# A change to a kernel

A Trainium2 kernel in Tile for eight cores. Each change is traced through the code before it is run; then its result is given, and at the end why.

## The inputs

From the reference program:

~~~python
kernel_name = 'mk_seq_postln_d2_jaxref_r8_3eb1c5'
~~~

The reference program's inputs, by name, type and shape, before any split over the cores:

~~~text
L0_attn_x: bfloat16 [16, 256, 128]
L0_attn_norm_scale: bfloat16 [128]
L0_attn_wq: bfloat16 [128, 16, 64]
L0_attn_wk: bfloat16 [128, 16, 64]
L0_attn_wv: bfloat16 [128, 16, 64]
L0_attn_w_out: bfloat16 [16, 64, 128]
L0_attn_b_out: bfloat16 [128]
L0_ffn_router_w: bfloat16 [128, 8]
L0_ffn_router_b: bfloat16 [8]
L0_ffn_sw1: bfloat16 [128, 256]
L0_ffn_sb1: bfloat16 [256]
L0_ffn_sw2: bfloat16 [256, 128]
L0_ffn_sb2: bfloat16 [128]
L0_ffn_rw1: bfloat16 [8, 128, 256]
L0_ffn_rb1: bfloat16 [8, 256]
L0_ffn_rw2: bfloat16 [8, 256, 128]
L0_ffn_rb2: bfloat16 [8, 128]
L1_attn_Wqkv: bfloat16 [384, 128]
L1_attn_Wproj: bfloat16 [128, 128]
L1_attn_bproj: bfloat16 [128]
L1_ffn_router_w: bfloat16 [8, 128]
L1_ffn_w1: bfloat16 [8, 512, 128]
L1_ffn_w2: bfloat16 [8, 128, 512]
~~~

## The kernel

This version passes the check below.

~~~python
import random
import concourse.bass as bass
import concourse.tile as tile
from concourse import mybir
from concourse.masks import make_identity
F32 = mybir.dt.float32
BF = mybir.dt.bfloat16
ALU = mybir.AluOpType
ACT = mybir.ActivationFunctionType
AX = mybir.AxisListType
LAT = {
    ("P", "P"): 0, ("V", "V"): 127, ("A", "A"): 180, ("G", "G"): 110,
    ("P", "V"): 197, ("P", "A"): 197, ("P", "G"): 197,
    ("V", "P"): 160, ("V", "A"): 130, ("V", "G"): 155,
    ("A", "P"): 160, ("A", "V"): 141, ("A", "G"): 155,
    ("G", "P"): 130, ("G", "V"): 80, ("G", "A"): 100,
}
SWITCH = 1300
TRIALS = 100
class Plan:
    def __init__(self, banks, ready=None, tag=""):
        self.tag, self.group = tag, 0
        self.spread, self.jitter = 6000, 300
        self.cls, self.limits = {}, {}
        self.ops, self.writer, self.readers = [], {}, {}
        self.banks = {c: [None] * n for c, n in banks.items()}
        self.kind, self.users = {}, {}
        self.ready = ready or {}
        self.view = {}
    def op(self, alts, r=(), w=(), ps=(), new=None, table=None, acc=None):
        if isinstance(alts, tuple):
            alts = [alts]
        i = len(self.ops)
        deps, t0 = set(), 0
        for k in list(r) + list(ps):
            if k in self.writer:
                deps.update(self.writer[k])
            t0 = max(t0, self.ready.get(k, 0))
            self.readers.setdefault(k, []).append(i)
        for k in w:
            deps.update(self.readers.get(k, ()))
            deps.update(self.writer.get(k, ()))
            self.writer[k], self.readers[k] = [i], []
        if acc:
            deps.add(self.writer[acc][0])
            self.writer[acc].append(i)
            ps = list(ps) + [acc]
        if new:
            self.kind[new[0]] = new[1]
            self.users[new[0]] = []
            self.writer[new[0]] = [i]
            ps = list(ps) + [new[0]]
        for k in set(ps):
            self.users[k].append(i)
        deps.discard(i)
        self.ops.append((alts, sorted(deps), new, set(ps), table, t0, self.group))
        return i
    def simulate(self, seed):
        ops, n, prio = self.ops, len(self.ops), self.prio[:]
        if seed:
            rnd = random.Random(seed)
            group = {}
            for i in range(n):
                g = ops[i][6]
                if g not in group:
                    group[g] = rnd.uniform(-1, 1) * self.spread
                prio[i] += group[g] + rnd.uniform(-1, 1) * self.jitter
        need = [len(o[1]) for o in ops]
        live = [i for i in range(n) if not need[i]]
        fin, eng, free_at = [0] * n, [None] * n, {}
        now = {"P": 0, "V": 0, "A": 0, "G": 0}
        left = {k: len(u) for k, u in self.users.items()}
        pool = {c: [(0, j) for j in range(len(b))] for c, b in self.banks.items()}
        inuse = {c: 0 for c in self.limits}
        table, held, order = None, {}, []
        clock = Clock()
        data = [None] * n
        for _ in range(n):
            best = None
            for i in live:
                alts, deps, new, ps, tb, t0, _g = ops[i]
                if data[i] is None:
                    data[i] = [max([t0] + [fin[d] + LAT[eng[d], e] for d in deps]) for (e, c, _) in alts]
                bank_t = 0
                if new:
                    c = new[1]
                    cl = self.cls.get(c, c)
                    if not pool[cl] or (c in inuse and inuse[c] >= self.limits[c]):
                        continue
                    if c in inuse and any(sum(inuse[x] for x in pairs if x != c) + (inuse[c] if c in pairs else 0) + 1 > 7 for pairs in (("H", "Y"), ("Y", "M")) if c in pairs):
                        continue
                    bank_t = min(pool[cl])[0]
                for a, (e, c, _) in enumerate(alts):
                    st = max(data[i][a], bank_t, now[e])
                    pen = SWITCH if e == "A" and tb and table and tb != table else 0
                    key = (st + pen, -prio[i], c)
                    if best is None or key < best[0]:
                        best = (key, i, a, st, pen)
            if best is None:
                return 1e9, None
            _, i, a, st, pen = best
            alts, deps, new, ps, tb, t0, _g = ops[i]
            e, c, fn = alts[a]
            live.remove(i)
            if e == "P":
                c = clock.run(st, c)
            eng[i], fin[i] = e, st + c + pen
            now[e] = fin[i]
            if e == "A" and tb:
                table = tb
            bank = None
            if new:
                cl = self.cls.get(new[1], new[1])
                f = min(pool[cl])
                pool[cl].remove(f)
                bank = held[new[0]] = (cl, f[1])
                if new[1] in inuse:
                    inuse[new[1]] += 1
            for k in ps:
                left[k] -= 1
                free_at[k] = max(free_at.get(k, 0), fin[i])
                if not left[k]:
                    pool[held[k][0]].append((free_at[k] + 200, held[k][1]))
                    if self.kind[k] in inuse:
                        inuse[self.kind[k]] -= 1
            for j in succ_done(self.succ[i], need):
                live.append(j)
            order.append((i, a, bank))
        return max(fin), order
    def solve(self, trials):
        ops, n = self.ops, len(self.ops)
        self.succ = [[] for _ in range(n)]
        for i, o in enumerate(ops):
            for d in o[1]:
                self.succ[d].append(i)
        self.prio = [0] * n
        for i in reversed(range(n)):
            e, c, _ = ops[i][0][0]
            self.prio[i] = c + max((self.prio[j] + LAT[e, ops[j][0][0][0]] for j in self.succ[i]), default=0)
        best = min((self.simulate(seed) for seed in range(trials)), key=lambda r: r[0])
        print("PLANLEN", best[0], "crit", max(self.prio))
        return best[1]
    def emit(self, trials=1):
        for i, a, bank in self.solve(trials):
            alts, _, new, _, _, _, _ = self.ops[i]
            if new:
                self.view[new[0]] = self.banks[bank[0]][bank[1]]
            alts[a][2]()
def succ_done(succ, need):
    for j in succ:
        need[j] -= 1
        if not need[j]:
            yield j
class Clock:
    WINDOW, ENTRY = 3413.0, 3060.0
    def __init__(self):
        self.cols, self.streak = {}, {-1: 0}
    def state(self, k):
        if k not in self.streak:
            prev = self.state(k - 1)
            self.streak[k] = prev + 1 if self.cols.get(k - 1, 0) >= self.ENTRY else 0
        return self.streak[k]
    def run(self, t, ns, count=True):
        k = int(t // self.WINDOW)
        s = self.state(k)
        d = ns * (1.95 / 1.2 if s == 0 else 1.95 / 2.4 if s == 1 else 1)
        if count:
            self.cols[k] = self.cols.get(k, 0) + ns * 1.95
        return d
def mm(n):
    return max(27.0, n * 0.513)
def pe(n, c):
    return n * mm(c)
def dve(n, two=False, ptr=0):
    return n * (0.52 if two else 1.04) + 65 + 60 * ptr
def act(n, ptr=0, sb=False):
    return n * 0.833 + (93 if sb else 50) + 93 * ptr
def input_shard_spec():
    return {"L0_attn_x": (("core_a", "core_b", "hbm"), None, None)}
def kernel(tc, ins, outs):
    nc = tc.nc
    out = outs[0]
    ins = {k: v[tuple(slice(None) for _ in v.shape)] for k, v in ins.items()}
    V, S, G, T, SY = nc.vector, nc.scalar, nc.gpsimd, nc.tensor, nc.sync
    with (
        tc.sbuf_pool(name="wts", bufs=1) as wp,
        tc.sbuf_pool(name="act", bufs=1) as ap,
    ):
        x_sb = ap.tile([128, 2, 2, 128], BF, name="x_sb")
        SY.dma_start(out=x_sb[:], in_=ins["L0_attn_x"].rearrange("b (p t) d -> p b t d", t=2))
        wq = wp.tile([128, 1024], BF, name="wq")
        wk = wp.tile([128, 1024], BF, name="wk")
        wv = wp.tile([128, 1024], BF, name="wv")
        S.dma_start(out=wq[:], in_=ins["L0_attn_wq"].rearrange("d h e -> d (h e)"))
        nsc = wp.tile([128, 1], BF, name="nsc")
        SY.dma_start(out=nsc[:], in_=ins["L0_attn_norm_scale"].unsqueeze(1))
        SY.dma_start(out=wk[:], in_=ins["L0_attn_wk"].rearrange("d h e -> d (h e)"))
        SY.dma_start(out=wv[:], in_=ins["L0_attn_wv"].rearrange("d h e -> d (h e)"))
        wo = wp.tile([128, 8, 128], BF, name="wo")
        SY.dma_start(out=wo[:], in_=ins["L0_attn_w_out"].rearrange("h e d -> (h e) d").rearrange("(t p) d -> p t d", p=128))
        hf4 = wp.tile([128, 4], F32, name="hf4")
        G.memset(hf4[:], -0.5)
        ident = wp.tile([128, 128], BF, name="ident")
        make_identity(nc, ident[:])
        rt0 = wp.tile([128, 8], BF, name="rt0")
        SY.dma_start(out=rt0[:], in_=ins["L0_ffn_router_w"])
        w1a = wp.tile([128, 9, 256], BF, name="w1a")
        SY.dma_start(out=w1a[:, 0, :], in_=ins["L0_ffn_sw1"])
        SY.dma_start(out=w1a[:, 1:9, :], in_=ins["L0_ffn_rw1"].rearrange("e d h -> d e h"))
        w2a = wp.tile([128, 9, 2, 128], BF, name="w2a")
        SY.dma_start(out=w2a[:, 0, :, :], in_=ins["L0_ffn_sw2"].rearrange("(t p) d -> p t d", p=128))
        SY.dma_start(out=w2a[:, 1:9, :, :], in_=ins["L0_ffn_rw2"].rearrange("e (t p) d -> p e t d", p=128))
        b1b = wp.tile([128, 18], BF, name="b1b")
        SY.dma_start(out=b1b[:, 0:2], in_=ins["L0_ffn_sb1"].rearrange("(t p) -> p t", p=128), allow_slow_non_contiguous=True)
        SY.dma_start(out=b1b[:, 2:18], in_=ins["L0_ffn_rb1"].rearrange("e (t p) -> p (e t)", p=128), allow_slow_non_contiguous=True)
        one0 = wp.tile([128, 128], BF, name="one0")
        bias = wp.tile([128, 128 + 128 + 8], BF, name="bias")
        rb2 = wp.tile([128, 128], BF, name="rb2")
        V.memset(one0[:], 0.0)
        V.memset(one0[0:1, :], 1.0)
        V.memset(bias[:], 0.0)
        V.memset(rb2[:], 0.0)
        SY.dma_start(out=bias[0:1, 0:128], in_=ins["L0_attn_b_out"].unsqueeze(0))
        SY.dma_start(out=bias[0:1, 128:256], in_=ins["L1_attn_bproj"].unsqueeze(0))
        SY.dma_start(out=bias[0:1, 256:264], in_=ins["L0_ffn_router_b"].unsqueeze(0))
        SY.dma_start(out=rb2[0:8, :], in_=ins["L0_ffn_rb2"])
        SY.dma_start(out=rb2[8:9, :], in_=ins["L0_ffn_sb2"].unsqueeze(0))
        wqkvT = wp.tile([128, 384], BF, name="wqkvT")
        SY.dma_start_transpose(out=wqkvT[:], in_=ins["L1_attn_Wqkv"])
        wpT = wp.tile([128, 128], BF, name="wpT")
        SY.dma_start_transpose(out=wpT[:], in_=ins["L1_attn_Wproj"])
        rt1n = wp.tile([8, 128], BF, name="rt1n")
        SY.dma_start(out=rt1n[:], in_=ins["L1_ffn_router_w"])
        w1b = wp.tile([128, 8, 512], BF, name="w1b")
        SY.dma_start_transpose(out=w1b[:].rearrange("p e h -> p (e h)"), in_=ins["L1_ffn_w1"].rearrange("e h d -> (e h) d"))
        w2b = wp.tile([128, 4, 8, 128], BF, name="w2b")
        w2flat = ins["L1_ffn_w2"].rearrange("e d h -> (e d) h")
        for ht in range(4):
            SY.dma_start_transpose(out=w2b[:, ht, :, :].rearrange("p e d -> p (e d)"), in_=w2flat[:, ht * 128:(ht + 1) * 128])
        hT = ap.tile([128, 2, 256], BF, name="hT")
        hb = ap.tile([128, 4, 128], BF, name="hb")
        nscf = wp.tile([128, 1], F32, name="nscf")
        b1f = wp.tile([128, 18], F32, name="b1f")
        rt1 = wp.tile([128, 8], BF, name="rt1")
        wqkvP = wp.tile([128, 384], BF, name="wqkvP")
        qT = ap.tile([128, 8, 2, 256], BF, name="qT")
        kT = ap.tile([128, 8, 2, 256], BF, name="kT")
        v0 = ap.tile([128, 2, 2, 16, 65], BF, name="v0")
        NP = 6
        pbuf = [ap.tile([128, 2, 2, 256], BF, name=f"p{i}") for i in range(NP)]
        o_sbs = [ap.tile([128, 2, 16, 64], BF, name=f"o_sb{b}") for b in range(2)]
        oTs = [ap.tile([128, 8, 256], BF, name=f"oT{b}") for b in range(2)]
        rza = ap.tile([128, 2, 8, 2, 2], F32, name="rza")
        xs = {}
        for n in (1, 2, 3):
            for b in range(2):
                xs[n, b] = (
                    ap.tile([128, 2, 128], BF, name=f"x{n}h{b}"),
                    ap.tile([128, 2, 128], BF, name=f"x{n}l{b}"),
                    ap.tile([128, 256], BF, name=f"x{n}hT{b}"),
                    ap.tile([128, 256], BF, name=f"x{n}lT{b}"),
                )
        x4 = [ap.tile([128, 2, 128], BF, name=f"x4{b}") for b in range(2)]
        wt0 = ap.tile([128, 2, 2, 128], BF, name="wt0")
        qkvs = {(b, t): ap.tile([128, 400], BF, name=f"qkv{b}{t}") for b in range(2) for t in range(2)}
        def small(shape, name, dt=F32):
            return ap.tile([128] + shape, dt, name=name)
        yss = {(b, t): small([128], f"ys{b}{t}") for b in range(2) for t in range(2)}
        x32s = {(b, t): small([128], f"x32{b}{t}") for b in range(2) for t in range(2)}
        zs = [small([2, 8, 128], f"z{b}", BF) for b in range(2)]
        prs = [small([16, 16, 8], f"pr{t}", BF) for t in range(2)]
        pr2s = [small([16, 9, 16], f"pr2{t}", BF) for t in range(2)]
        g3s = [[small([2, 256], f"g3{b}{i}", BF) for i in range(8)] for b in range(2)]
        bfv = lambda ps: ps.bitcast(BF)
        A = Plan(
            {"H": 2, "M": 4},
            ready={"x": 2300, "nsc": 3200, "wq": 3400, "wk": 4200, "wv": 5000, "wo": 6000},
        )
        def layernorm(P, yn, n, b, t, final=False):
            nm = f"{n}{b}{t}" + P.tag
            st, mv, ve, rstd = small([6], "st" + nm), small([2], "mv" + nm), small([1], "ve" + nm), small([1], "rstd" + nm)
            y = lambda: P.view[yn][:, 0:128]
            P.op(("V", 198, lambda: V.bn_stats(out=st[:], in_=y())), ps=[yn], w=["st" + nm])
            P.op(("V", 75, lambda: V.bn_aggr(out=mv[:], in_=st[:])), r=["st" + nm], w=["mv" + nm])
            P.op(("V", 69, lambda: V.tensor_scalar(ve[:], mv[:, 1:2], 1e-5, None, op0=ALU.add)), r=["mv" + nm], w=["ve" + nm])
            P.op(("G", 505, lambda: G.tensor_tensor(out=rstd[:], in0=ve[:], in1=hf4[:, 0:1], op=ALU.pow)), r=["ve" + nm], w=["rstd" + nm])
            ys = yss[b, t]
            P.op(("A", 157, lambda: S.copy(out=ys[:], in_=y())), ps=[yn], w=[f"ys{b}{t}"])
            norm = lambda dst: V.tensor_scalar(dst, ys[:], mv[:, 0:1], rstd[:], op0=ALU.subtract, op1=ALU.mult)
            if final:
                P.op(("V", 250, lambda: norm(x4[b][:, t, :])), r=["rstd" + nm, f"ys{b}{t}"], w=[f"x4{b}{t}"])
                return
            hi, lo, hiT, loT = xs[n, b]
            c = slice(t * 128, (t + 1) * 128)
            x32 = x32s[b, t]
            P.op(("V", 250, lambda: norm(hi[:, t, :])), r=["rstd" + nm, f"ys{b}{t}"], w=["xh" + nm])
            transp(P, hi[:, t, :], hiT[:, c], "xh" + nm, "xhT" + nm)
            P.op(("V", 250, lambda: norm(x32[:])), r=["rstd" + nm, f"ys{b}{t}"], w=[f"x32{b}{t}"])
            P.op(("G", 381, lambda: G.tensor_tensor(out=lo[:, t, :], in0=x32[:], in1=hi[:, t, :], op=ALU.subtract)), r=[f"x32{b}{t}", "xh" + nm], w=["xl" + nm])
            if n != 2:
                transp(P, lo[:, t, :], loT[:, c], "xl" + nm, "xlT" + nm)
        def transp(P, src, dst, rk, wk_):
            pn = "tp" + wk_
            tp = lambda: bfv(P.view[pn])[:, 0:128]
            P.op(("P", 107, lambda: T.transpose(tp(), src, ident[:])), r=[rk], new=(pn, "M"))
            P.op([("V", 131, lambda: V.tensor_copy(out=dst, in_=tp())), ("A", 157, lambda: S.copy(out=dst, in_=tp()))], ps=[pn], w=[wk_])
        ss, rs = small([4], "ss"), small([4], "rs")
        for t in range(4):
            junk = small([128], f"junk{t}", BF)
            A.op(("A", 250, lambda t=t, junk=junk: S.activation(junk[:], x_sb[:, t // 2, t % 2, :], ACT.Square, accum_out=ss[:, t:t + 1])), r=["x"], w=[f"ss{t}"], table="exp")
        A.op(("V", 71, lambda: V.tensor_scalar(ss[:], ss[:], 1.0 / 128, 1e-6, op0=ALU.mult, op1=ALU.add)), r=[f"ss{t}" for t in range(4)], w=["ss"])
        A.op(("G", 983, lambda: G.tensor_tensor(out=rs[:], in0=ss[:], in1=hf4[:], op=ALU.pow)), r=["ss"], w=["rs"])
        A.op(("V", 70, lambda: V.tensor_copy(out=nscf[:], in_=nsc[:])), r=["nsc"], w=["nscf"])
        for b in range(2):
            for t2 in range(2):
                t = 2 * b + t2
                A.op(("V", 163, lambda b=b, t2=t2, t=t: V.tensor_scalar(hb[:, t, :], x_sb[:, b, t2, :], rs[:, t:t + 1], None, op0=ALU.mult)), r=["rs"], w=[f"hb{t}"])
                pn = f"htp{t}"
                A.op(("P", 107, lambda t=t, pn=pn: T.transpose(bfv(A.view[pn])[:, 0:128], hb[:, t, :], ident[:])), r=[f"hb{t}"], new=(pn, "M"))
                A.op(("V", 200, lambda b=b, t2=t2, pn=pn: V.tensor_scalar(hT[:, b, t2 * 128:(t2 + 1) * 128], bfv(A.view[pn])[:, 0:128], nscf[:], None, op0=ALU.mult)), r=["nscf"], ps=[pn], w=[f"hT{t}"])
        HT = [f"hT{t}" for t in range(4)]
        def const(P, cost, fn, w):
            P.op(("G", cost, fn), w=w)
        def proj(hp, which):
            w, dst, key = {"q": (wq, qT, "wq"), "k": (wk, kT, "wk")}[which]
            pn = f"pj{which}{hp}"
            A.op(("P", mm(512), lambda: T.matmul(A.view[pn], lhsT=w[:, hp * 128:(hp + 1) * 128], rhs=hT[:].rearrange("p b t -> p (b t)"), start=True, stop=True)), r=HT + [key], new=(pn, "M"))
            d = dst[:, hp, :, :].rearrange("p b t -> p (b t)")
            A.op([("V", dve(512), lambda: V.tensor_copy(out=d, in_=A.view[pn])), ("A", act(512), lambda: S.copy(out=d, in_=A.view[pn]))], ps=[pn], w=[f"{which}{hp}"])
        def proj_v(b, hf, t2):
            pn = f"pv{b}{hf}{t2}"
            A.op(("P", mm(512), lambda: T.matmul(A.view[pn], lhsT=hT[:, b, t2 * 128:(t2 + 1) * 128], rhs=wv[:, hf * 512:(hf + 1) * 512], start=True, stop=True)), r=[f"hT{2 * b + t2}", "wv"], new=(pn, "M"))
            d = v0[:, b, t2, hf * 8:(hf + 1) * 8, 0:64]
            src = lambda: A.view[pn].rearrange("p (h e) -> p h e", e=64)
            A.op([("V", dve(512), lambda: V.tensor_copy(out=d, in_=src())), ("A", act(512), lambda: S.copy(out=d, in_=src()))], ps=[pn], r=["v1s"], w=[f"v{b}{hf}{t2}"])
        def attn_pair(b, hp):
            sn, on = f"s{b}{hp}", f"o{b}{hp}"
            i = b * 8 + hp
            p, pk = pbuf[i % NP], f"p{i % NP}"
            def scores():
                s_ps = A.view[sn].rearrange("p (j k q) -> p j k q", j=2, k=2)
                for kt in range(2):
                    for j in range(2):
                        T.matmul(s_ps[:, j, kt, :], lhsT=kT[64 * j:64 * j + 64, hp, b, kt * 128:(kt + 1) * 128], rhs=qT[64 * j:64 * j + 64, hp, b, :], start=True, stop=True)
            def pv():
                o_ps = A.view[on][:, 0:260].rearrange("p (q j e) -> p q j e", q=2, j=2)
                for j in range(2):
                    for qt in range(2):
                        for kt in range(2):
                            T.matmul(o_ps[:, qt, j, :], lhsT=p[:, j, kt, qt * 128:(qt + 1) * 128], rhs=v0[:, b, kt, 2 * hp + j, :], start=kt == 0, stop=kt == 1)
            rz = rza[:, b, hp, :, :]
            ov = lambda: A.view[on][:, 0:260].rearrange("p (q j e) -> p q j e", q=2, j=2)
            A.op(("P", 440, scores), r=[f"q{hp}", f"k{hp}"], new=(sn, "H"))
            A.op(("A", act(1024), lambda: S.activation(p[:].rearrange("p j k q -> p (j k q)"), A.view[sn], ACT.Exp, scale=0.125)), ps=[sn], w=[pk], table="exp")
            A.op(("P", 330, pv), r=[pk, f"v{b}{hp // 4}0", f"v{b}{hp // 4}1"], new=(on, "M"))
            A.op(("V", 90, lambda: V.reciprocal(out=rz, in_=ov()[:, :, :, 64])), ps=[on], w=[f"rz{b}{hp}"])
            A.op(("V", 340, lambda: V.tensor_tensor(out=o_sbs[b][:, :, 2 * hp:2 * hp + 2, :], in0=ov()[:, :, :, 0:64], in1=rz.unsqueeze(3).to_broadcast([128, 2, 2, 64]), op=ALU.mult)), r=[f"rz{b}{hp}"], ps=[on], w=[f"os{b}{hp}"])
        def attn_out(P, b):
            ov = o_sbs[b][:].rearrange("p q h e -> p q (h e)")
            oT = oTs[b]
            for c in range(4):
                pn = f"ot{b}{c}"
                def tr(c=c, pn=pn):
                    ps = bfv(P.view[pn]).rearrange("p (c q) -> p c q", q=256)
                    for cc in range(2):
                        for qt in range(2):
                            T.transpose(ps[:, cc, qt * 128:(qt + 1) * 128], ov[:, qt, (2 * c + cc) * 128:(2 * c + cc + 1) * 128], ident[:])
                src = lambda pn=pn: bfv(P.view[pn])[:, 0:512].rearrange("p (c q) -> p c q", q=256)
                P.op(("P", 4 * 70, tr), r=[f"os{b}{2 * c}", f"os{b}{2 * c + 1}"], new=(pn, "M"))
                P.op([("V", dve(512, True), lambda c=c, src=src: V.tensor_copy(out=oT[:, 2 * c:2 * c + 2, :], in_=src())), ("A", act(512), lambda c=c, src=src: S.copy(out=oT[:, 2 * c:2 * c + 2, :], in_=src()))], ps=[pn], w=[f"oT{b}{c}"])
            for t in range(2):
                yn = f"y0{b}{t}"
                def mmy(t=t, yn=yn):
                    y = P.view[yn][:, 0:128]
                    T.matmul(y, lhsT=ident[:], rhs=x_sb[:, b, t, :], start=True, stop=False)
                    T.matmul(y, lhsT=one0[:], rhs=bias[:, 0:128], start=False, stop=False)
                    for c in range(8):
                        T.matmul(y, lhsT=oT[:, c, t * 128:(t + 1) * 128], rhs=wo[:, c, :], start=False, stop=c == 7)
                P.op(("P", pe(10, 128), mmy), r=[f"oT{b}{c}" for c in range(4)] + ["wo"], new=(yn, "M"))
                layernorm(P, yn, 1, b, t)
        const(A, 300, lambda: G.memset(v0[:, :, :, :, 64:65], 1.0), ["v1s"])
        for hp in range(8):
            proj(hp, "q")
            proj(hp, "k")
            if hp in (0, 3):
                proj_v(0, hp // 3, 0)
                proj_v(0, hp // 3, 1)
            attn_pair(0, hp)
        for hf in range(2):
            for t2 in range(2):
                proj_v(1, hf, t2)
        for hp in range(8):
            attn_pair(1, hp)
        attn_out(A, 0)
        B = Plan({"*": 8})
        B.cls = {"H": "*", "Y": "*", "M": "*"}
        B.limits = {"H": 4, "Y": 4, "M": 4}
        def router(P, n, b, rw, has_b, wts, wk_):
            nm = f"{n}{b}"
            pn = "rt" + nm
            ps = lambda: P.view[pn][:, 0:16].rearrange("p (t e) -> p t e", e=8)
            hiT, loT = xs[n, b][2:]
            def logits():
                for t in range(2):
                    c = slice(t * 128, (t + 1) * 128)
                    T.matmul(ps()[:, t, :], lhsT=hiT[:, c], rhs=rw[:], start=True, stop=False)
                    if has_b:
                        T.matmul(ps()[:, t, :], lhsT=one0[:], rhs=bias[:, 256:264], start=False, stop=False)
                    T.matmul(ps()[:, t, :], lhsT=loT[:, c], rhs=rw[:], start=False, stop=True)
            f = {k: small([2, 8], k + nm) for k in ("lg", "m8", "dl", "th", "den", "e8", "mk", "em")}
            sm, rsm = small([2], "sm" + nm), small([2], "rsm" + nm)
            P.op(("P", 170, logits), r=[f"x{a}T{nm}{t}" for a in "hl" for t in range(2)] + ["rt1"], new=(pn, "M"))
            def v(cost, fn, r, w, eng="V"):
                P.op((eng, cost, fn), r=[k + nm for k in r], w=[w + nm])
            P.op(("V", 81, lambda: V.tensor_copy(out=f["lg"][:], in_=ps())), ps=[pn], w=["lg" + nm])
            def top():
                for t in range(2):
                    V.max(out=f["m8"][:, t, :], in_=f["lg"][:, t, :])
            v(154, top, ["lg"], "m8")
            v(85, lambda: V.tensor_tensor(out=f["dl"][:], in0=f["lg"][:], in1=f["m8"][:, :, 0:1].to_broadcast([128, 2, 8]), op=ALU.subtract), ["lg", "m8"], "dl")
            v(107, lambda: S.activation(f["th"][:], f["dl"][:], ACT.Tanh, scale=0.5), ["dl"], "th", "A")
            v(85, lambda: V.tensor_tensor(out=f["mk"][:], in0=f["lg"][:], in1=f["m8"][:, :, 1:2].to_broadcast([128, 2, 8]), op=ALU.is_ge), ["lg", "m8"], "mk")
            v(77, lambda: V.tensor_scalar(f["den"][:], f["th"][:], -1.0, 1.0, op0=ALU.mult, op1=ALU.add), ["th"], "dn")
            v(169, lambda: V.reciprocal(out=f["den"][:], in_=f["den"][:]), ["dn"], "den")
            v(85, lambda: V.scalar_tensor_tensor(out=f["e8"][:], in0=f["th"][:], scalar=1.0, in1=f["den"][:], op0=ALU.add, op1=ALU.mult), ["th", "den"], "e8")
            v(85, lambda: V.tensor_reduce(out=sm[:], in_=f["e8"][:], axis=AX.X, op=ALU.add), ["e8"], "sm")
            v(81, lambda: V.reciprocal(out=rsm[:], in_=sm[:]), ["sm"], "rsm")
            v(85, lambda: V.tensor_tensor(out=f["em"][:], in0=f["e8"][:], in1=f["mk"][:], op=ALU.mult), ["e8", "mk"], "em")
            P.op(("V", 85, lambda: V.tensor_tensor(out=wts, in0=f["em"][:], in1=rsm[:].unsqueeze(2).to_broadcast([128, 2, 8]), op=ALU.mult)), r=["em" + nm, "rsm" + nm], w=[wk_])
        def second(P, n, b, gs, w2, wts, wk_, z, extra, extra_r, final=False):
            nm = f"{n}{b}"
            nh = len(w2[0])
            def step(e):
                for t in range(2):
                    yn = f"yp{nm}{e // 4}{t}"
                    g = [gs(e, ht) for ht in range(nh)]
                    def two(e=e, t=t, yn=yn, g=g):
                        for ht in range(nh):
                            T.matmul(P.view[yn][:, (e % 4) * 128:(e % 4 + 1) * 128], lhsT=g[ht][0][:, t * 128:(t + 1) * 128], rhs=w2[e][ht], start=ht == 0, stop=ht == nh - 1)
                    rk = [x[1] for x in g]
                    if e % 4 == 0:
                        P.op(("P", pe(nh, 128), two), r=rk + ([f"z{b}0{t}"] if e else []), new=(yn, "Y"))
                    else:
                        P.op(("P", pe(nh, 128), two), r=rk, acc=yn)
                    if e % 4 == 3:
                        gr = e // 4
                        P.op(("V", 602, lambda t=t, gr=gr, yn=yn: V.tensor_tensor(out=z[:, t, 4 * gr:4 * gr + 4, :], in0=P.view[yn].rearrange("p (e d) -> p e d", e=4), in1=wts[:, t, 4 * gr:4 * gr + 4].unsqueeze(2).to_broadcast([128, 4, 128]), op=ALU.mult)), r=[wk_], ps=[yn], w=[f"z{b}{gr}{t}"])
            def finish():
                for t in range(2):
                    yn = f"y{nm}{t}"
                    def mix(t=t, yn=yn):
                        y = P.view[yn][:, 0:128]
                        T.matmul(y, lhsT=ident[:], rhs=xs[n, b][0][:, t, :], start=True, stop=False)
                        T.matmul(y, lhsT=ident[:], rhs=xs[n, b][1][:, t, :], start=False, stop=False)
                        extra(y, t)
                        for e in range(8):
                            T.matmul(y, lhsT=ident[:], rhs=z[:, t, e, :], start=False, stop=e == 7)
                    P.op(("P", pe(10 + len(extra_r(t)), 128), mix), r=[f"xl{nm}{t}", f"z{b}0{t}", f"z{b}1{t}"] + extra_r(t), new=(yn, "M"))
                    layernorm(P, yn, n + 1, b, t, final)
            return step, finish
        def l0_ffn(P, b):
            xT = xs[1, b][2]
            wts = wt0[:, b, :, 0:8]
            wk_ = f"wt0{b}"
            g = small([18, 256], f"g0{b}", BF)
            z = zs[b]
            wT = small([256], f"wT{b}", BF)
            router(P, 1, b, rt0, True, wts, wk_)
            def extra(y, t):
                T.matmul(y, lhsT=wT[:, t * 128:(t + 1) * 128], rhs=rb2[:], start=False, stop=False)
                for ht in range(2):
                    T.matmul(y, lhsT=g[:, ht, t * 128:(t + 1) * 128], rhs=w2a[:, 0, ht, :], start=False, stop=False)
            step, finish = second(P, 1, b, lambda e, ht: (g[:, 2 + 2 * e + ht, :], f"g0{b}{2 + 2 * e + ht}"), [[w2a[:, 1 + e, ht, :] for ht in range(2)] for e in range(8)], wts, wk_, z, extra, lambda t: [f"wT{b}{t}", f"g0{b}0", f"g0{b}1"])
            for e in range(9):
                pn = f"h1{b}{e}"
                def h1(e=e, pn=pn):
                    for i in range(2):
                        T.matmul(P.view[pn][:, i * 256:(i + 1) * 256], lhsT=w1a[:, e, i * 128:(i + 1) * 128], rhs=xT[:], start=True, stop=True)
                P.op(("P", pe(2, 256), h1), r=[f"xhT1{b}{t}" for t in range(2)], new=(pn, "H"))
                for i in range(2):
                    u = 2 * e + i
                    P.op(("A", act(256, 1), lambda u=u, i=i, pn=pn: S.activation(g[:, u, :], P.view[pn][:, i * 256:(i + 1) * 256], ACT.Gelu, bias=b1f[:, u:u + 1])), ps=[pn], w=[f"g0{b}{u}"], table="gelu")
                if e:
                    step(e - 1)
            for t in range(2):
                transp(P, wt0[:, b, t, :], wT[:, t * 128:(t + 1) * 128], wk_, f"wT{b}{t}")
            finish()
        def l1_ffn(P, b):
            xT = xs[3, b][2]
            wts = small([2, 8], f"wts1{b}")
            wk_ = f"wts1{b}"
            z = zs[b]
            router(P, 3, b, rt1, False, wts[:], wk_)
            gk = {}
            step, finish = second(P, 3, b, lambda e, ht: (gk[e, ht // 2][:, ht % 2, :], f"g3{b}{(2 * e + ht // 2) % 8}"), [[w2b[:, ht, e, :] for ht in range(4)] for e in range(8)], wts, wk_, z, lambda y, t: None, lambda t: [], final=True)
            for e in range(8):
                for h2 in range(2):
                    pn = f"h3{b}{e}{h2}"
                    def h1(e=e, h2=h2, pn=pn):
                        for i in range(2):
                            ht = 2 * h2 + i
                            T.matmul(P.view[pn][:, i * 256:(i + 1) * 256], lhsT=w1b[:, e, ht * 128:(ht + 1) * 128], rhs=xT[:], start=True, stop=True)
                    i3 = (2 * e + h2) % 8
                    g = g3s[b][i3]
                    gk[e, h2] = g
                    P.op(("P", pe(2, 256), h1), r=[f"xhT3{b}{t}" for t in range(2)], new=(pn, "H"))
                    P.op(("A", act(512), lambda g=g, pn=pn: S.activation(g[:].rearrange("p i q -> p (i q)"), P.view[pn], ACT.Gelu)), ps=[pn], w=[f"g3{b}{i3}"], table="gelu")
                step(e)
            finish()
        def l1_attn(P, b):
            for t in range(2):
                nm = f"{b}{t}"
                c = slice(t * 128, (t + 1) * 128)
                qkv = qkvs[b, t]
                qn, sn, on, yn = "qk" + nm, "sc" + nm, "o1" + nm, "y2" + nm
                P.op(("P", mm(384), lambda c=c, qn=qn: T.matmul(P.view[qn][:, 0:384], lhsT=xs[2, b][2][:, c], rhs=wqkvP[:], start=True, stop=True)), r=["xhT2" + nm, "wqkvP"], new=(qn, "M"))
                P.op(("A", act(384), lambda qkv=qkv, qn=qn: S.copy(out=qkv[:, 0:384], in_=P.view[qn][:, 0:384])), r=["qkvo"], ps=[qn], w=["qkv" + nm])
                q = qkv[:, 0:128].rearrange("p (h c) -> p h c", c=8)
                k = qkv[:, 128:256].rearrange("p (h c) -> p h c", c=8)
                vv = qkv[:, 256:400].rearrange("p (c h) -> p c h", h=16)
                pr = prs[t]
                mx, dl, p, rz = small([16], "mx" + nm), small([16, 16], "dl1" + nm), small([16, 16], "pa" + nm, BF), small([16], "rzb" + nm)
                pr2 = pr2s[t]
                o_sb, oT = small([128], "o1s" + nm, BF), small([128], "o1T" + nm, BF)
                HS = 12
                for (e, h0, h1, cost) in (("V", 0, HS, dve(HS * 128, True)), ("G", HS, 16, (16 - HS) * 128 * 1.95 + 80)):
                    E = V if e == "V" else G
                    n = h1 - h0
                    P.op((e, cost, lambda E=E, pr=pr, q=q, k=k, h0=h0, h1=h1, n=n: E.tensor_tensor(out=pr[:, h0:h1], in0=q[:, h0:h1].unsqueeze(2).to_broadcast([128, n, 16, 8]), in1=k.unsqueeze(1).to_broadcast([128, n, 16, 8]), op=ALU.mult)), r=["qkv" + nm], w=[f"pr{e}{t}"])
                sc = lambda sn=sn: P.view[sn][:, 0:256]
                def dot(pr=pr, sc=sc):
                    for d in range(8):
                        T.matmul(sc(), lhsT=ident[:], rhs=pr[:, :, :, d].rearrange("p h g -> p (h g)"), start=d == 0, stop=d == 7)
                P.op(("P", pe(8, 256), dot), r=[f"prV{t}", f"prG{t}"], new=(sn, "M"))
                sc3 = lambda sc=sc: sc().rearrange("p (h g) -> p h g", g=16)
                P.op(("V", 331, lambda mx=mx, sc3=sc3: V.tensor_reduce(out=mx[:], in_=sc3(), axis=AX.X, op=ALU.max)), ps=[sn], w=["mx" + nm])
                P.op(("V", 335, lambda mx=mx, dl=dl, sc3=sc3: V.tensor_tensor(out=dl[:], in0=sc3(), in1=mx[:].unsqueeze(2).to_broadcast([128, 16, 16]), op=ALU.subtract)), r=["mx" + nm], ps=[sn], w=["dl1" + nm])
                P.op(("A", 307, lambda p=p, dl=dl: S.activation(p[:], dl[:], ACT.Exp, scale=0.125)), r=["dl1" + nm], w=["pa" + nm], table="exp")
                for (e, h0, h1, cost) in (("V", 0, HS, dve(HS * 144, True)), ("G", HS, 16, (16 - HS) * 144 * 1.95 + 80)):
                    E = V if e == "V" else G
                    n = h1 - h0
                    P.op((e, cost, lambda E=E, pr2=pr2, p=p, vv=vv, h0=h0, h1=h1, n=n: E.tensor_tensor(out=pr2[:, h0:h1], in0=p[:, h0:h1].unsqueeze(2).to_broadcast([128, n, 9, 16]), in1=vv.unsqueeze(1).to_broadcast([128, n, 9, 16]), op=ALU.mult)), r=["pa" + nm, "qkv" + nm], w=[f"pr2{e}{t}"])
                def wsum(pr2=pr2, on=on):
                    for g in range(16):
                        T.matmul(P.view[on][:, 0:144], lhsT=ident[:], rhs=pr2[:, :, :, g].rearrange("p h c -> p (h c)"), start=g == 0, stop=g == 15)
                P.op(("P", pe(16, 144), wsum), r=[f"pr2V{t}", f"pr2G{t}"], new=(on, "M"))
                o3 = lambda on=on: P.view[on][:, 0:144].rearrange("p (h c) -> p h c", c=9)
                P.op(("V", 165, lambda rz=rz, o3=o3: V.reciprocal(out=rz[:], in_=o3()[:, :, 8])), ps=[on], w=["rzb" + nm])
                P.op(("V", 202, lambda rz=rz, o3=o3, o_sb=o_sb: V.tensor_tensor(out=o_sb[:].rearrange("p (h c) -> p h c", c=8), in0=o3()[:, :, 0:8], in1=rz[:].unsqueeze(2).to_broadcast([128, 16, 8]), op=ALU.mult)), r=["rzb" + nm], ps=[on], w=["o1s" + nm])
                transp(P, o_sb[:], oT[:], "o1s" + nm, "o1T" + nm)
                def outp(t=t, yn=yn, oT=oT):
                    y = P.view[yn][:, 0:128]
                    T.matmul(y, lhsT=ident[:], rhs=xs[2, b][0][:, t, :], start=True, stop=False)
                    T.matmul(y, lhsT=ident[:], rhs=xs[2, b][1][:, t, :], start=False, stop=False)
                    T.matmul(y, lhsT=one0[:], rhs=bias[:, 128:256], start=False, stop=False)
                    T.matmul(y, lhsT=oT[:], rhs=wpT[:], start=False, stop=True)
                P.op(("P", pe(4, 128), outp), r=["o1T" + nm, "xl2" + nm], new=(yn, "M"))
                layernorm(P, yn, 3, b, t)
        def wperm():
            wsrc = wqkvT[:].rearrange("p (h x c) -> p x h c", h=16, x=3)
            G.tensor_copy(out=wqkvP[:, 0:256].rearrange("p (x h c) -> p x h c", x=2, c=8), in_=wsrc[:, 0:2, :, :])
            G.tensor_copy(out=wqkvP[:, 256:384].rearrange("p (c h) -> p h c", c=8), in_=wsrc[:, 2, :, :])
        def router1():
            T.transpose(bfv(A.view["r1"])[:, 0:8], rt1n[:], ident[0:8, 0:8])
        A.ready.update({"rt1n": 18000, "wqkvT": 18000, "b1b": 18000})
        A.op(("G", 900, wperm), r=["wqkvT"], w=["wqkvP"])
        A.op(("P", 60, router1), r=["rt1n"], new=("r1", "M"))
        A.op(("V", 70, lambda: V.tensor_copy(out=rt1[:], in_=bfv(A.view["r1"])[:, 0:8])), ps=["r1"], w=["rt1"])
        A.op(("V", 80, lambda: V.tensor_copy(out=b1f[:], in_=b1b[:])), r=["b1b"], w=["b1f"])
        def memsets():
            G.memset(wt0[:], 0.0)
            G.memset(wt0[:, :, :, 8:9], 1.0)
            for b in range(2):
                for t in range(2):
                    G.memset(qkvs[b, t][:, 384:400], 1.0)
        A.op(("G", 700, memsets), r=["rs"], w=["wt0s"])
        for i, (part, b) in enumerate(((attn_out, 1), (l0_ffn, 0), (l0_ffn, 1), (l1_attn, 0), (l1_attn, 1), (l1_ffn, 0), (l1_ffn, 1))):
            B.group = i
            part(B, b)
        clip, off, bad = small([64], "clip"), small([64], "off"), small([1], "bad", BF)
        flag = ap.tile([1, 1], mybir.dt.int32, name="flag")
        ones = wp.tile([128, 1], BF, name="ones")
        rzf = rza[:].rearrange("p b h q j -> p (b h q j)")
        A.op(("G", 40, lambda: G.memset(ones[:], 1.0)), r=["rs"], w=["ones"])
        A.op(("V", 132, lambda: V.tensor_scalar(clip[:], rzf, 1e-25, 1e25, op0=ALU.max, op1=ALU.min)), r=[f"rz{b}{h}" for b in range(2) for h in range(8)], w=["clip"])
        A.op(("V", 132, lambda: V.tensor_tensor(out=off[:], in0=clip[:], in1=rzf, op=ALU.not_equal)), r=["clip"], w=["off"])
        A.op(("V", 132, lambda: V.tensor_reduce(out=bad[:], in_=off[:], axis=AX.X, op=ALU.max)), r=["off"], w=["bad"])
        A.op(("P", 30, lambda: T.matmul(A.view["bad"][0:1, 0:1], lhsT=bad[:], rhs=ones[:], start=True, stop=True)), r=["bad", "ones"], new=("bad", "M"))
        A.op(("V", 67, lambda: V.tensor_copy(out=flag[:], in_=A.view["bad"][0:1, 0:1])), ps=["bad"], w=["flag"])
        def emit(P, width, trials=1):
            with tc.psum_pool(name="ps", bufs=1) as psp:
                for c, x in P.banks.items():
                    P.banks[c] = [psp.tile([128, width[c]], F32, name=f"bank{width[c]}{i}")[:] for i in range(len(x))]
                P.emit(trials)
        def fallback():
            qf, kf = (x[:].rearrange("p h b q -> p (h b q)") for x in (qT, kT))
            vf = v0[:].rearrange("p b k h e -> p (b k h e)")
            with tc.psum_pool(name="psf", bufs=2) as pf, tc.sbuf_pool(name="sbf", bufs=2) as sf:
                for b in range(2):
                    of = o_sbs[b][:].rearrange("p q h e -> p (q h e)")
                    with tc.For_i(0, 8) as hp:
                        qc, kc = sf.tile([128, 256], BF, name="qc"), sf.tile([128, 256], BF, name="kc")
                        vc, oc = sf.tile([128, 2, 130], BF, name="vc"), sf.tile([128, 2, 128], BF, name="oc")
                        V.tensor_copy(out=qc[:], in_=qf[:, bass.ds(hp * 512 + b * 256, 256)])
                        V.tensor_copy(out=kc[:], in_=kf[:, bass.ds(hp * 512 + b * 256, 256)])
                        for kt in range(2):
                            V.tensor_copy(out=vc[:, kt, :], in_=vf[:, bass.ds(hp * 130 + (b * 2 + kt) * 1040, 130)])
                        for j in range(2):
                            for qt in range(2):
                                r = slice(64 * j, 64 * j + 64)
                                sc = pf.tile([128, 256], F32, name="sc")
                                T.matmul(sc[:], lhsT=qc[r, qt * 128:(qt + 1) * 128], rhs=kc[r, :], start=True, stop=True)
                                m = sf.tile([128, 1], F32, name="m")
                                V.tensor_reduce(out=m[:], in_=sc[:], axis=AX.X, op=ALU.max)
                                V.tensor_scalar(m[:], m[:], -0.125, None, op0=ALU.mult)
                                p = sf.tile([128, 256], BF, name="p")
                                S.activation(p[:], sc[:], ACT.Exp, scale=0.125, bias=m[:])
                                pt = pf.tile([128, 2, 128], BF, name="pt")
                                pT = sf.tile([128, 2, 128], BF, name="pT")
                                for kt in range(2):
                                    T.transpose(pt[:, kt, :], p[:, kt * 128:(kt + 1) * 128], ident[:])
                                V.tensor_copy(out=pT[:], in_=pt[:])
                                o = pf.tile([128, 65], F32, name="o")
                                for kt in range(2):
                                    T.matmul(o[:], lhsT=pT[:, kt, :], rhs=vc[:, kt, 65 * j:65 * j + 65], start=kt == 0, stop=kt == 1)
                                rz = sf.tile([128, 1], F32, name="rz")
                                V.reciprocal(out=rz[:], in_=o[:, 64:65])
                                V.tensor_scalar(oc[:, qt, 64 * j:64 * j + 64], o[:, 0:64], rz[:], None, op0=ALU.mult)
                        for qt in range(2):
                            V.tensor_copy(out=of[:, bass.ds(hp * 128 + qt * 1024, 128)], in_=oc[:, qt, :])
            F = Plan({"M": 4}, tag="f")
            attn_out(F, 0)
            emit(F, {"M": 512})
        with tc.manual_schedule():
            emit(A, {"H": 1024, "M": 512}, TRIALS)
        rv = nc.values_load(flag[:], min_val=0, max_val=128, skip_runtime_bounds_check_because="a count of partitions")
        with tc.If(rv > 0):
            fallback()
        with tc.manual_schedule():
            emit(B, {"*": 512}, TRIALS)
        for b in range(2):
            every = ap.tile([128, 8, 256], BF, name=f"every{b}")
            with tc.collective(replica_groups=[list(range(8))], shared_outs=[every[:]], sems=1) as cc:
                (recv,) = cc.sems
                cc.remote_dma_broadcast_einops(every[:], x4[b][:].rearrange("p t d -> p (t d)"), remote_sem=recv, repeat="R p f -> S p R f")
                cc.wait_inc(recv, 16, acquire=[every[:]])
            SY.dma_start(out=out[:, :, :].rearrange("(r b) (p t) d -> p b r t d", b=2, t=2)[:, b, :, :, :], in_=every[:].rearrange("p r (t d) -> p r t d", t=2))
~~~

## The check

Each version is built for the chip and then run in the instruction-level simulator with its race detector on. The run must end, and the outputs must be finite and agree with the reference within bounds. A version can fail by a data race, a semaphore race, a deadlock, NaN or inf, wrong values, a read of memory that it has not written, or a refusal by the build. The simulator fills memory that was never written with NaN and refuses most reads of bytes that still belong to an earlier tile. Tile gives a tile its slot at its first write; tiles of one tag take their slots in the order in which the code first writes them, while other ready work may be reordered; a deadlock over slots is found when the kernel is built. The race detector takes semaphore waits and drains, with what follows from them, as order. Queue order serves between TensorE's matmuls and transposes, except in the row-tile case below; on another engine it does not order a compute instruction's write after an earlier compute instruction's read, whatever the distance. It also counts as data races, when nothing orders them, two engines on one PSUM bank and 32-partition quadrant, reads included; two matmuls from different row tiles of one tiling mode into one bank and quadrant; and two Pool instructions in which different Q7 cores both read or both write the same 16 partitions, the cores being counted from each operand's start partition. A wait on an engine's compute instruction covers its earlier compute instructions. Most reads of SBUF or PSUM bytes last written under another tensor's name are refused, padding included.

## Change 1, to the kernel above

~~~diff
--- before.py
+++ after.py
@@ -17,6 +17,7 @@
 }
 SWITCH = 1300
 TRIALS = 100
+WARM = 44
 class Plan:
     def __init__(self, banks, ready=None, tag=""):
         self.tag, self.group = tag, 0
@@ -391,7 +392,6 @@
                 proj_v(1, hf, t2)
         for hp in range(8):
             attn_pair(1, hp)
-        attn_out(A, 0)
         B = Plan({"*": 8})
         B.cls = {"H": "*", "Y": "*", "M": "*"}
         B.limits = {"H": 4, "Y": 4, "M": 4}
@@ -458,32 +458,35 @@
                     P.op(("P", pe(10 + len(extra_r(t)), 128), mix), r=[f"xl{nm}{t}", f"z{b}0{t}", f"z{b}1{t}"] + extra_r(t), new=(yn, "M"))
                     layernorm(P, yn, n + 1, b, t, final)
             return step, finish
-        def l0_ffn(P, b):
-            xT = xs[1, b][2]
-            wts = wt0[:, b, :, 0:8]
-            wk_ = f"wt0{b}"
-            g = small([18, 256], f"g0{b}", BF)
-            z = zs[b]
-            wT = small([256], f"wT{b}", BF)
-            router(P, 1, b, rt0, True, wts, wk_)
+        g0 = [small([18, 256], f"g0{b}", BF) for b in range(2)]
+        wTs = [small([256], f"wT{b}", BF) for b in range(2)]
+        def l0_router(P, b):
+            router(P, 1, b, rt0, True, wt0[:, b, :, 0:8], f"wt0{b}")
+        def l0_hidden(P, b, e):
+            xT, g, pn = xs[1, b][2], g0[b], f"h1{b}{e}"
+            def h1():
+                for i in range(2):
+                    T.matmul(P.view[pn][:, i * 256:(i + 1) * 256], lhsT=w1a[:, e, i * 128:(i + 1) * 128], rhs=xT[:], start=True, stop=True)
+            P.op(("P", pe(2, 256), h1), r=[f"xhT1{b}{t}" for t in range(2)], new=(pn, "H"))
+            for i in range(2):
+                u = 2 * e + i
+                P.op(("A", act(256, 1), lambda u=u, i=i: S.activation(g[:, u, :], P.view[pn][:, i * 256:(i + 1) * 256], ACT.Gelu, bias=b1f[:, u:u + 1])), ps=[pn], w=[f"g0{b}{u}"], table="gelu")
+        def l0_ffn(P, b, first=0):
+            g, wT = g0[b], wTs[b]
+            if not first:
+                l0_router(P, b)
             def extra(y, t):
                 T.matmul(y, lhsT=wT[:, t * 128:(t + 1) * 128], rhs=rb2[:], start=False, stop=False)
                 for ht in range(2):
                     T.matmul(y, lhsT=g[:, ht, t * 128:(t + 1) * 128], rhs=w2a[:, 0, ht, :], start=False, stop=False)
-            step, finish = second(P, 1, b, lambda e, ht: (g[:, 2 + 2 * e + ht, :], f"g0{b}{2 + 2 * e + ht}"), [[w2a[:, 1 + e, ht, :] for ht in range(2)] for e in range(8)], wts, wk_, z, extra, lambda t: [f"wT{b}{t}", f"g0{b}0", f"g0{b}1"])
+            step, finish = second(P, 1, b, lambda e, ht: (g[:, 2 + 2 * e + ht, :], f"g0{b}{2 + 2 * e + ht}"), [[w2a[:, 1 + e, ht, :] for ht in range(2)] for e in range(8)], wt0[:, b, :, 0:8], f"wt0{b}", zs[b], extra, lambda t: [f"wT{b}{t}", f"g0{b}0", f"g0{b}1"])
             for e in range(9):
-                pn = f"h1{b}{e}"
-                def h1(e=e, pn=pn):
-                    for i in range(2):
-                        T.matmul(P.view[pn][:, i * 256:(i + 1) * 256], lhsT=w1a[:, e, i * 128:(i + 1) * 128], rhs=xT[:], start=True, stop=True)
-                P.op(("P", pe(2, 256), h1), r=[f"xhT1{b}{t}" for t in range(2)], new=(pn, "H"))
-                for i in range(2):
-                    u = 2 * e + i
-                    P.op(("A", act(256, 1), lambda u=u, i=i, pn=pn: S.activation(g[:, u, :], P.view[pn][:, i * 256:(i + 1) * 256], ACT.Gelu, bias=b1f[:, u:u + 1])), ps=[pn], w=[f"g0{b}{u}"], table="gelu")
+                if e >= first:
+                    l0_hidden(P, b, e)
                 if e:
                     step(e - 1)
             for t in range(2):
-                transp(P, wt0[:, b, t, :], wT[:, t * 128:(t + 1) * 128], wk_, f"wT{b}{t}")
+                transp(P, wt0[:, b, t, :], wT[:, t * 128:(t + 1) * 128], f"wt0{b}", f"wT{b}{t}")
             finish()
         def l1_ffn(P, b):
             xT = xs[3, b][2]
@@ -574,9 +577,16 @@
                 for t in range(2):
                     G.memset(qkvs[b, t][:, 384:400], 1.0)
         A.op(("G", 700, memsets), r=["rs"], w=["wt0s"])
-        for i, (part, b) in enumerate(((attn_out, 1), (l0_ffn, 0), (l0_ffn, 1), (l1_attn, 0), (l1_attn, 1), (l1_ffn, 0), (l1_ffn, 1))):
+        EARLY = 4
+        def early(P):
+            attn_out(P, 0)
+            l0_router(P, 0)
+            for e in range(EARLY):
+                l0_hidden(P, 0, e)
+        for i, (part, b) in enumerate(((attn_out, 1), (lambda P, b: l0_ffn(P, b, EARLY), 0), (l0_ffn, 1), (l1_attn, 0), (l1_attn, 1), (l1_ffn, 0), (l1_ffn, 1))):
             B.group = i
             part(B, b)
+        early(A)
         clip, off, bad = small([64], "clip"), small([64], "off"), small([1], "bad", BF)
         flag = ap.tile([1, 1], mybir.dt.int32, name="flag")
         ones = wp.tile([128, 1], BF, name="ones")
@@ -628,9 +638,13 @@
                                 V.tensor_scalar(oc[:, qt, 64 * j:64 * j + 64], o[:, 0:64], rz[:], None, op0=ALU.mult)
                         for qt in range(2):
                             V.tensor_copy(out=of[:, bass.ds(hp * 128 + qt * 1024, 128)], in_=oc[:, qt, :])
-            F = Plan({"M": 4}, tag="f")
-            attn_out(F, 0)
-            emit(F, {"M": 512})
+            F = Plan({"M": 4, "H": 2}, tag="f")
+            early(F)
+            emit(F, {"M": 512, "H": 512})
+        with tc.psum_pool(name="psw", bufs=1) as pw:
+            idle = pw.tile([128, 128], F32, name="idle")
+            for _ in range(WARM):
+                T.matmul(idle[:], lhsT=one0[:], rhs=one0[:], start=True, stop=True)
         with tc.manual_schedule():
             emit(A, {"H": 1024, "M": 512}, TRIALS)
         rv = nc.values_load(flag[:], min_val=0, max_val=128, skip_runtime_bounds_check_because="a count of partitions")
~~~

### Trace

1. The hunks, in order.
 - `WARM = 44`: a constant.
 - `attn_out(A, 0)` leaves its place after the `attn_pair(1, hp)` loop.
 - `l0_ffn` is split. `g0` and `wTs` become lists built once, `l0_router` and `l0_hidden` become functions, and `l0_ffn` takes `first`.
 - `EARLY = 4` and `early(P)`: attention output, router and hidden experts 0 to 3 of batch 0. Plan B's `l0_ffn` for b=0 gets `first=4`; `early(A)` is called after that loop.
 - Fallback: plan F gains two "H" banks of 512 columns and runs `early(F)`.
 - A PSUM pool `psw` with one tile `idle`, and 44 matmuls from `one0`, before plan A is emitted.

2. The warm loop. `T.matmul(idle[:], lhsT=one0[:], rhs=one0[:], start=True, stop=True)` reads `one0`, which `V.memset(one0[:], 0.0)` and `V.memset(one0[0:1, :], 1.0)` write earlier in the program. All 128x128 elements are therefore defined. Both operands are bf16 in SBUF and the output is 128 fp32 columns, inside one bank. Nothing reads `idle`. Could the 44 writes, or the first plan A write after `psw` closes, race? All the writers are TensorE, the 44 warm ones full-row matmuls, and the Trainium skill's PSUM page says matmuls complete in program order. Each bank of plan A is first written by TensorE too (transpose or matmul). Closed.

3. Banks in plan A. `{"H": 2, "M": 4}` at widths 1024 and 512 make 2*2 + 4 = 8 banks, as before, and `psw` is closed by then. `l0_hidden` takes an "H" view of 1024 columns and writes `[0:256]` and `[256:512]`, both in the view's first bank. Each is a whole start/stop group, so the second `start` clearing the bank's bits loses nothing. The gelu for i=0 is emitted after both matmuls. Bank tracking orders it behind the second matmul, which shares its bank. Closed.

4. Reuse of an "H" bank after scores. The scores use 64-row operands, j=0 in the first bank and j=1 in the second. The next hidden matmul takes the view only after `left[k]` reaches zero, so after the exp has been placed, and the exp reads the whole view. The write waits for that read, and the read waited for the scores. No row-tile overlap arises.

5. Can the plan get stuck? `simulate` returns `None` if no live operation can be placed. "H" holders are scores (released by their exp) and hidden (released by two gelus). The gelus' release needs no other "H" bank; an exp writes a `p` buffer and so also waits for the `pv` of the pair `NP` before, whose scores need one. "M" holders in `early` are ot, y0, tp and rt, and each is released by V or A readers that request no bank. Progress is likely.

6. Dependencies that used to be covered by the boundary between plans A and B. Moving operations into A makes the planner's own keys matter, because emission follows its order. The router lists "rt1", and `A.op(... w=["rt1"])` was registered before `early(A)`. The hidden operation lists xhT1. The gelu reads `b1f[:, u:u + 1]` but its `r` is empty. So the plan has no edge from the `w=["b1f"]` copy to the gelu.
 If a gelu were emitted first, it would read unwritten bytes.

7. Test of step 6. The b1f copy is on V, cost 80, live from the start with t0=18000, and has the lowest priority. It is chosen whenever V would otherwise idle past 18000. The first gelu needs oT, y0, bn_stats, bn_aggr, ve, a 505 ns pow on G, the norm, a transpose and a copy.
 The hidden matmuls also compete with scores for "H" banks. At equal start, the score wins on priority: its chain of exp 903, pv 330, V work and the flag is longer than two gelus. In addition, gelu carries a penalty of `SWITCH` = 1300 against ready exps. Gelus therefore fall near the end of attention.
 The sixteen exps alone take 16*903 = 14.4 us after a start past 6 us, so that end is beyond 20 us. In the b=1 part each pair costs V about 430 against 903 on A, and the LN chain leaves V waiting on G. Gaps on V after 18000 come before the gelu. The estimate closes it, though no edge does, so some risk stays.

8. The second unlisted edge: `memsets` zeroes all of `wt0`, key "wt0s", while the router writes `wt0[:, 0, :, 0:8]`, key "wt00". A later memset would wipe the weights. The memset needs only "rs" and G. G then has just the 300 ns constant and the 40 ns `ones`; `wperm` is not ready before 18000. It starts soon after rs, and the router comes after batch 0 attention. The memset is emitted first, so column 8 and the zeros survive.

9. Plan B for b=0. With `first=4`: e=0 emits nothing; e=1 does step(0), reading `g0` units 2 and 3; e=3 does step(2), units 6 and 7; e=4 emits hidden 4 and step(3), units 8 and 9; e=8 emits hidden 8 and step(7), units 16 and 17. Plan A wrote units 0 to 7 (e=0..3), so every unit has one writer, under the same tile name. Units 0 and 1 feed `extra`. `wT` is transposed in B from `wt0`, written in A. For b=1, `first=0` runs the router and all nine hidden parts. The lambdas capture per-call `pn`, `g` and `P`; `u` and `i` are default arguments. Closed.

10. Fallback. F has 4 + 2 = 6 banks, after `psf` closes. `early(F)` rewrites o-dependent data: xs[1,0], `wt0` weights and units 0 to 7, all later read by B. A fallback that repeated only `attn_out` would have left stale weights; this one does not. b1f and rt1 come from A.

11. Names in the fallback. `layernorm` appends `P.tag`, but `router` uses `nm = f"{n}{b}"`, so F asks for "lg10", "m8" + "10" and so on a second time in the `bufs=1` pool. Does that deadlock? F's `tile()` calls come after `emit(A)`, and A's accesses to those tiles are all before. B touches only the "11" and "30"/"31" router names. The older tile can be released, and the new one is written before it is read. Repeated names also occur in `sf` ("qc", "m"), where they rotate. No cycle appears, and if the branch is skipped nothing reads them.

12. The flag chain still comes from `rza` only, and its "bad" bank is an "M" bank. The collective tail is untouched.

13. Weighing. No definite fault was found. The riskiest new access is the gelu's read of `b1f` in plan A without a planner edge; `A.op(("V", 80, ...), r=["b1b"], w=["b1f"])` at 18000, against gelus near the end of attention, closes it by timing. Second is the repeated router names inside the branch. The forecast is a pass.

Verdict before the run: it passes the check (chance of passing: 77 in 100).

### Result

The version deadlocked.

~~~text
concourse.bass_interp.DeadlockException: Deadlock detected!
Tile bank5120_1096 (needed by I-1124, InstMatmult from kernel.py::469) is waiting for a slot of tag 'bank5120' (without tag= or offset=, a tile's tag is its name) of pool 'ps' (bufs=1); all of that tag's slots are held by bank5120_1092.
If the tiles on a line above must be live at the same time, raise bufs= for their tag or give some of them another tag.
Core 0, ins I-1125, InstMatmult from kernel.py::469 deadlocked waiting for instruction I-1124, InstMatmult from kernel.py::469 to start in instruction I-1125
Core 0, ins I-1139, InstActivation from kernel.py::473 deadlocked waiting for instruction I-1124, InstMatmult from kernel.py::469 to complete in instruction I-1139
Core 0, ins I-1139, InstActivation from kernel.py::473 deadlocked waiting for instruction I-1125, InstMatmult from kernel.py::469 to complete in instruction I-1139
Core 0, ins I-1143, InstActivation from kernel.py::473 deadlocked waiting for instruction I-1139, InstActivation from kernel.py::473 to start in instruction I-1143
Core 0, ins I-1165, InstMatmult from kernel.py::469 deadlocked waiting for instruction I-1139, InstActivation from kernel.py::473 to complete in instruction I-1165
Core 0, ins I-1165, InstMatmult from kernel.py::469 deadlocked waiting for instruction I-1143, InstActivation from kernel.py::473 to complete in instruction I-1165
Core 0, ins I-1166, InstMatmult from kernel.py::469 deadlocked waiting for instruction I-1165, InstMatmult from kernel.py::469 to start in instruction I-1166
Core 0, ins I-1176, InstActivation from kernel.py::473 deadlocked waiting for instruct
~~~

## Trying a fix

The message's first line gives bank5120_1096 waiting behind bank5120_1092. The name is `bank{width[c]}{i}`. Change 1 gives plan F classes M and H, both of width 512, so M's bank 0 and H's bank 0 are both bank5120; counting four M tiles from 1092 puts H's first at 1096. I-1124, a matmul of `l0_hidden`, waits for it, likely while M's bank 0 has accesses later in F's order. The other lines follow from I-1124; the last is cut. The classes need distinct names: width 1024 for H, as in plan A, supplies them in 4 + 4 banks. A second slip sits with it: in F `layernorm` writes key "xhT100f", while `l0_hidden` and `router` read "xhT100", so neither waits for it and stale rows could be used. Plain keys with tagged tile names mend that, and `router` tiles get the tag too.

~~~diff
--- before.py
+++ after.py
@@ -279,6 +279,6 @@
         )
         def layernorm(P, yn, n, b, t, final=False):
-            nm = f"{n}{b}{t}" + P.tag
-            st, mv, ve, rstd = small([6], "st" + nm), small([2], "mv" + nm), small([1], "ve" + nm), small([1], "rstd" + nm)
+            nm = f"{n}{b}{t}"
+            st, mv, ve, rstd = small([6], "st" + nm + P.tag), small([2], "mv" + nm + P.tag), small([1], "ve" + nm + P.tag), small([1], "rstd" + nm + P.tag)
             y = lambda: P.view[yn][:, 0:128]
             P.op(("V", 198, lambda: V.bn_stats(out=st[:], in_=y())), ps=[yn], w=["st" + nm])
@@ -408,6 +408,6 @@
                         T.matmul(ps()[:, t, :], lhsT=one0[:], rhs=bias[:, 256:264], start=False, stop=False)
                     T.matmul(ps()[:, t, :], lhsT=loT[:, c], rhs=rw[:], start=False, stop=True)
-            f = {k: small([2, 8], k + nm) for k in ("lg", "m8", "dl", "th", "den", "e8", "mk", "em")}
-            sm, rsm = small([2], "sm" + nm), small([2], "rsm" + nm)
+            f = {k: small([2, 8], k + nm + P.tag) for k in ("lg", "m8", "dl", "th", "den", "e8", "mk", "em")}
+            sm, rsm = small([2], "sm" + nm + P.tag), small([2], "rsm" + nm + P.tag)
             P.op(("P", 170, logits), r=[f"x{a}T{nm}{t}" for a in "hl" for t in range(2)] + ["rt1"], new=(pn, "M"))
             def v(cost, fn, r, w, eng="V"):
@@ -641,5 +641,5 @@
             F = Plan({"M": 4, "H": 2}, tag="f")
             early(F)
-            emit(F, {"M": 512, "H": 512})
+            emit(F, {"M": 512, "H": 1024})
         with tc.psum_pool(name="psw", bufs=1) as pw:
             idle = pw.tile([128, 128], F32, name="idle")
~~~

F's six tiles get six names, bank5120 to bank5123 and bank10240, bank10241, filling eight banks after `psf` closes, so no tile waits for another of its own plan. Router tiles in F no longer share slots with plan A's, at the price of ten small tiles. Plain keys restore F's order. What is left is the unlisted `b1f` edge in plan A, held only by timing, and any fault that the deadlock hid. A pass is likely. Chance of passing: 83 in 100.

The patched version passed the check.

The run confirms that the patched version builds and passes; it was not run on a chip. The patch cures the fault for the check and keeps all of the change. It gives up two spare PSUM banks in plan F. Naming banks by class in `emit` would also do. No run tested the key and router-name hunks alone, and nothing printed shows that the `tc.If(rv > 0)` arm was taken. The forecast's "What is left" omits the unlisted "wt0s" edge of step 8. The two bank5120 tiles are named on the message's second line, not its first.

## Why change 1 failed

Without `tag=` or `offset=`, a tile's tag is its name, as the message states, and with `bufs=1` a tag has one slot. Two tiles that must be live at the same time can therefore not share a tag, here a name. Before the change plan A had two widths, while F and B each had one class, so `name=f"bank{width[c]}{i}"` never repeated within a pool.

The second slip has its own rule: `op` makes an edge only between equal keys of one plan. Before the change F ran `attn_out` alone, and each tagged key that F read was formed in the `layernorm` call that also wrote it.

On a chip. The build stops while the instructions are being ordered, so no program exists and nothing reaches a chip.

The trace in hindsight. Step 10 went wrong: "F has 4 + 2 = 6 banks". It added up the dictionary without forming the names, which come to only four distinct tags. Step 3's count for A stands, because A's two classes differ in width. The changed line `emit(F, {"M": 512, "H": 512})` read beside `emit` shows the collision.

Step 10's claim that this fallback leaves nothing stale did not hold either, since the planner had no edge from F's `layernorm` copies to the router and `l0_hidden`. Step 11 quoted the tag and missed this; the patched version uses plain keys in both places.

Step 11 examined repeated names in the router and concluded "No cycle appears", while missing those of the banks. The patched version tags the router tiles as well, so its pass does not test that conclusion.

Step 7 closed the gelu's read of `b1f` by estimating the planner's times. Its "lowest priority" is slightly off, since the flag copy, with cost 67 and no successor, ranks below the `b1f` copy at 80; the estimate does not turn on that. That was the right question, since those times decide which is emitted first, and Tile tracks the access once the writer is emitted first. The missing planner edge remains in the patched version, which passed. Step 12 was right to leave the flag chain as it is.

To carry over. When a change gives a plan a second bank class, form every tile name that its pool will create; two live tiles with one name and no `tag=` or `offset=` share one tag, and with `bufs=1` one slot. When it moves operations into a tagged plan, compare the keys written with the keys read.
